# A change to a kernel

A Trainium2 kernel in raw Bass. Each change is traced through the code before it is run; then its result is given, and at the end why.

## The inputs

From the reference program:

~~~python
kernel_name = 'mk_adaln_d2_jaxref_r8_9cf02e'
~~~

The reference program's inputs, by name, type and shape:

~~~text
L0_attn_x: float32 [8, 256, 128]
L0_attn_wq: float32 [128, 8, 128]
L0_attn_wk: float32 [128, 8, 128]
L0_attn_wv: float32 [128, 8, 128]
L0_attn_wo: float32 [8, 128, 128]
L0_ffn_q_nw: float32 [255, 128]
L0_ffn_q_nb: float32 [255]
L0_ffn_q_w1: float32 [256, 128, 16]
L0_ffn_q_b1: float32 [256, 16]
L0_ffn_q_w2: float32 [256, 16, 128]
L0_ffn_q_b2: float32 [256, 128]
L0_ffn_k_nw: float32 [255, 128]
L0_ffn_k_nb: float32 [255]
L0_ffn_k_w1: float32 [256, 128, 16]
L0_ffn_k_b1: float32 [256, 16]
L0_ffn_k_w2: float32 [256, 16, 128]
L0_ffn_k_b2: float32 [256, 128]
L0_ffn_v_nw: float32 [255, 128]
L0_ffn_v_nb: float32 [255]
L0_ffn_v_w1: float32 [256, 128, 16]
L0_ffn_v_b1: float32 [256, 16]
L0_ffn_v_w2: float32 [256, 16, 128]
L0_ffn_v_b2: float32 [256, 128]
L0_ffn_f_nw: float32 [255, 128]
L0_ffn_f_nb: float32 [255]
L0_ffn_f_w1: float32 [256, 128, 16]
L0_ffn_f_b1: float32 [256, 16]
L0_ffn_f_w2: float32 [256, 16, 128]
L0_ffn_f_b2: float32 [256, 128]
L0_c: float32 [8, 128]
L0_wmod: float32 [128, 768]
L1_attn_W_in: float32 [128, 512]
L1_attn_conv_w: float32 [256, 4]
L1_attn_conv_b: float32 [256]
L1_attn_W_x: float32 [256, 96]
L1_attn_W_dt: float32 [64, 256]
L1_attn_b_dt: float32 [256]
L1_attn_A_log: float32 [256, 16]
L1_attn_D: float32 [256]
L1_attn_W_out: float32 [256, 128]
L1_ffn_Wqkv: float32 [6, 128, 3072]
L1_ffn_q_scale: float32 [6, 64]
L1_ffn_k_scale: float32 [6, 64]
L1_ffn_Wo: float32 [6, 1024, 128]
L1_ffn_ln_g: float32 [6, 128]
L1_ffn_ln_b: float32 [6, 128]
L1_ffn_W1: float32 [6, 128, 682]
L1_ffn_b1: float32 [6, 682]
L1_ffn_W2: float32 [6, 341, 128]
L1_ffn_b2: float32 [6, 128]
L1_c: float32 [8, 128]
L1_wmod: float32 [128, 768]
~~~

## The kernel

This version passes the check below. Parts that the changes do not touch are left out, as marked.

~~~python
import math
import numpy as np
import concourse.bass as bass
from concourse import mybir
from contextlib import ExitStack
F32 = mybir.dt.float32
BF16 = mybir.dt.bfloat16
ALU = mybir.AluOpType
ACT = mybir.ActivationFunctionType
AX = mybir.AxisListType
NB, T, D = 8, 256, 128
NT = T // 128
# ... lines 13 to 15 left out
DI, NS, DTR, KC = 256, 16, 64, 4
L1, H1, E1, W = 6, 16, 64, 32
EH = E1 // 2
FI = int(D * 4 * 2 / 3)
# ... lines 20 to 23 left out
    def __init__(self, sem, per, credit=0):
        self.sem, self.per, self.credit = sem, per, credit
    def at(self, it, k, lag=0):
        return it * self.per + (k + self.credit - lag)
# ... lines 28 to 30 left out
        self.filled = [ctx.enter_context(nc.semaphore(f"filled{b}")) for b in range(8)]
        self.drained = [ctx.enter_context(nc.semaphore(f"drained{b}")) for b in range(8)]
        self.base_filled, self.base_drained = [0] * 8, [0] * 8
class Jobs:
    def __init__(self, banks, plan, iterations):
        self.banks, self.iterations, self.at = banks, iterations, {}
# ... lines 37 to 42 left out
    def out(self, name):
        return self.banks.ps[:, self.at[name][0], :]
    def free(self, it, name):
        b, _, before = self.at[name]
        return self.banks.drained[b], it * self.nd[b] + (self.banks.base_drained[b] + before + 1)
    def filled(self, it, name):
        b, n, _ = self.at[name]
        return self.banks.filled[b], it * self.nf[b] + (self.banks.base_filled[b] + n)
    def sem_filled(self, name):
        return self.banks.filled[self.at[name][0]]
    def sem_drained(self, name):
        return self.banks.drained[self.at[name][0]]
# ... lines 55 to 58 left out
class Core:
    def __init__(self, nc, ctx, dram):
        self.nc, self.ctx, self.dram = nc, ctx, dram
        self.banks = Banks(nc, ctx)
# ... lines 63 to 69 left out
    def sb(self, ctx, name, shape, dt=F32):
        return ctx.enter_context(self.nc.sbuf_tensor(name, shape, dt))
    def sem(self, name):
        return self.ctx.enter_context(self.nc.semaphore(name))
# ... lines 74 to 77 left out
        self.c, self.jobs, self.name = core, jobs, name
        self.cent, self.sq, self.rs = cent, sq, rs
# ... lines 80 to 82 left out
        self.c.nc.tensor.matmul(self.jobs.out(self.name + "mean")[:, 0:T], self.c.mean_w[:, :], src,
                                               start=True, stop=True).then_inc(self.jobs.sem_filled(self.name + "mean"), 1)
# ... lines 85 to 89 left out
        self.c.nc.tensor.matmul(self.jobs.out(self.name + "var")[:, 0:T], self.c.mean_w[:, :],
                                               self.sq[:, :], start=True, stop=True).then_inc(self.jobs.sem_filled(self.name + "var"), 1)
# ... lines 92 to 95 left out
                                                         ALU.subtract).then_inc(self.jobs.sem_drained(self.name + "mean"), 1)
        dve.drain()
        dve.sem_inc(self.centered.sem, 1)
    def act_square(self, act, it, k=1):
        act.wait_ge(self.centered.sem, self.centered.at(it, k))
        self.c.nc.scalar.activation(self.sq[:, :], self.cent[:, :], ACT.Square).then_inc(self.squared.sem, 1)
    def act_root(self, act, it, k, sample=False):
        self.act_square(act, it, k)
        self.act_rsqrt(act, it, sample)
    def act_rsqrt(self, act, it, sample=False):
# ... lines 106 to 118 left out
        last = nc.scalar.activation(self.rs[:, :], self.rs[:, :], ACT.Exp, scale=-0.5)
        last.then_inc(self.jobs.sem_drained(self.name + "var"), 1)
        act.drain()
        act.sem_inc(self.scaled.sem, 1)
def cols(b):
    return bass.ds(b * T, T)
def spread(ap, n, at=1):
    shape = list(ap.shape)
    shape.insert(at, n)
    return ap.unsqueeze(at).broadcast_to(shape)
# ... lines 129 to 131 left out
        sb = lambda *a: core.sb(ctx, *a)
# ... lines 133 to 137 left out
        jobs = Jobs(core.banks, [("mod0", 0, 1), ("mod1", 1, 1)], 1)
# ... lines 139 to 191 left out
def attention0(core):
    nc, d = core.nc, core.dram
    with ExitStack() as ctx:
        sb = lambda *a: core.sb(ctx, *a)
        wq, wk, wv, wo = (sb(n, [128, H0 * D]) for n in ("wq0", "wk0", "wv0", "wo0"))
# ... lines 197 to 201 left out
        V = sb("V0", [128, NT, H0 * D])
        sq, a, bq, c, rq, qk = (sb(n + "0", [128, 2, 2 * T]) for n in ("sq", "a", "bq", "cq", "rq", "qkn"))
# ... lines 204 to 207 left out
        S = lambda n, per, credit=0: Count(core.sem("l0a_" + n), per, credit)
        centered, squared, scaled, h_ready = S("centered", 1), S("squared", 1), S("scaled", 1), S("h_ready", 1)
        V_ready, sq_ready, ab_ready, c_ready = S("V_ready", 4), S("sq_ready", H0), S("ab_ready", H0), S("c_ready", H0)
        rq_ready, qkn_ready = S("rq_ready", H0), S("qkn_ready", H0, 2)
        P_ready, P_masked = S("P_ready", H0, 2), S("P_masked", H0)
        rd_ready, o_ready = S("rd_ready", H0), S("o_ready", H0, 2)
# ... lines 214 to 224 left out
        jobs = Jobs(core.banks, plan, NB)
# ... lines 226 to 287 left out
                        last = nc.tensor.matmul(jobs.out("WO")[:, 0:T], wo[:, i * D:(i + 1) * D], oT[:, i, :],
                                                start=(i == 0), stop=(i == H0 - 1))
                    last.then_inc(jobs.sem_filled("WO"), 1)
# ... lines 291 to 398 left out
                    nc.vector.scalar_tensor_tensor(x[:, cols(b)], jobs.out("WO")[:, 0:T],
                                                                core.mod[0][:, 2, bass.ds(b, 1)], x[:, cols(b)],
                                                                ALU.mult, ALU.add).then_inc(jobs.sem_drained("WO"), 1)
# ... lines 402 to 406 left out
        sb = lambda *a: core.sb(ctx, *a)
# ... lines 408 to 410 left out
        self.w1 = [sb(f"w1_{n}", [128, NCH * 128]) for n in nets]
        self.b1 = [sb(f"b1_{n}", [128, NCH]) for n in nets]
        self.w2 = [sb(f"w2_{n}", [128, NCH * D]) for n in nets]
# ... lines 414 to 421 left out
def routed0(core):
# ... lines 423 to 426 left out
    with ExitStack() as ctx:
        sb = lambda *a: core.sb(ctx, *a)
        F = Routed(core, ctx, "f")
# ... lines 430 to 436 left out
        hid = sb("hid", [128, 4, 2 * T])
        qkv = sb("qkv1", [128, 3, T])
        V = sb("V1", [128, T])
        P, PT = sb("P1", [128, NT, T]), sb("PT1", [128, NT, T])
        mx, sm, rsm = (sb(n, [128, NT]) for n in ("mx1", "sm1", "rsm1"))
        S = lambda n, per, credit=0: Count(core.sem("l0f_" + n), per, credit)
# ... lines 443 to 445 left out
        qkv_ready, V_ready, mx_ready, e_ready, P_ready, PT_ready, y_ready = (
# ... lines 447 to 461 left out
        jobs = Jobs(core.banks, plan, NB)
# ... lines 463 to 465 left out
        with nc.Block() as block:
# ... lines 467 to 470 left out
            def _(pe):
# ... lines 472 to 481 left out
                def turn(b, i, g):
                    pe.wait_ge(*jobs.free(b, f"T{i}"))
                    for lt in range(2):
                        for t in range(NT):
                            last = nc.tensor.transpose(jobs.out(f"T{i}")[:, lt * T + t * 128:lt * T + (t + 1) * 128],
                                                       pb[:, g + t, lt * 128:(lt + 1) * 128], core.ident[:, :])
                    last.then_inc(jobs.sem_filled(f"T{i}"), 1)
# ... lines 489 to 544 left out
                        last = nc.tensor.matmul(jobs.out("S")[:, t * T:(t + 1) * T], qkv[:, 0, t * 128:(t + 1) * 128],
                                                qkv[:, 1, :], start=True, stop=True)
                    last.then_inc(jobs.sem_filled("S"), 1)
# ... lines 548 to 605 left out
                    last.then_inc(jobs.sem_drained("S"), 1)
# ... lines 607 to 631 left out
            def _(dve):
                dve.wait_ge(R.loads, R.total)
                def decide(b, ids, g):
# ... lines 635 to 641 left out
                    two = lambda t, n: t[:, 0:g, 0:2 * n].rearrange("p g (n two) -> p g n two", two=2)
# ... lines 643 to 690 left out
                    nc.vector.tensor_reduce(mx[:, :], jobs.out("S").rearrange("p (a b) -> p a b", a=NT), axis=AX.X, op=ALU.max)
# ... lines 692 to 715 left out
def mamba1(core):
    nc, d = core.nc, core.dram
    NG = NS // 2
    with ExitStack() as ctx:
        sb = lambda *a: core.sb(ctx, *a)
        win, wx, wdt, wout = sb("win", [128, 2 * DI]), sb("wx", [128, 2, 96]), sb("wdt", [64, DI]), sb("wout", [128, 2, D])
        cw, cb, bdt = sb("convw", [128, 2, KC]), sb("convb", [128, 2]), sb("bdt", [128, 2])
# ... lines 723 to 727 left out
        xc, xs, sres, u, e, dt, du, yy = (sb(n + "2", [128, 2, T]) for n in ("xc", "xs", "sres", "u", "e", "dt", "du", "yy"))
# ... lines 729 to 731 left out
        S = lambda n, per, credit=0: Count(core.sem("l1a_" + n), per, credit)
        centered, squared, scaled, h_ready = S("centered", 1), S("squared", 1), S("scaled", 1), S("h_ready", 1)
        xp_ready, conv_ready, xs_ready, xdbl_ready, u_ready, soft_ready = (
# ... lines 735 to 742 left out
        jobs = Jobs(core.banks, plan, NB)
# ... lines 744 to 746 left out
        with nc.Block() as block:
            @block.sync
            def _(sp):
                for dst, n in ((win[:, :], "win"), (wx[:, :, :], "wx"), (wdt[:, :], "wdt"), (wout[:, :, :], "wout"),
                               (cw[:, :, :], "convw"), (cb[:, :], "convb"), (bdt[:, :], "bdt"), (A[:, :, :], "A_log"),
                               (Dp[:, :], "Dp"), (sel[:, :], "sel")):
                    sp.dma_start(dst, d[n]).then_inc(loads, 16)
                sp.wait_ge(loads, 160)
# ... lines 755 to 761 left out
            def _(pe):
                pe.wait_ge(loads, 160)
                pe.sem_inc(hC_used.sem, hC_used.credit)
                with pe.Fori(0, NB) as b:
# ... lines 766 to 768 left out
                    for i in range(2):
# ... lines 770 to 774 left out
                        last.then_inc(jobs.sem_filled(f"X{i}"), 1)
                    pe.wait_ge(xs_ready.sem, xs_ready.at(b, 1))
# ... lines 777 to 779 left out
                    last.then_inc(jobs.sem_filled("XD"), 1)
# ... lines 781 to 785 left out
                    last.then_inc(jobs.sem_filled("DT"), 1)
                    for g in range(NG + 1):
                        if g < NG:
                            for name, at in ((f"B{g}", 0), (f"C{g}", NS)):
# ... lines 790 to 795 left out
                                last.then_inc(jobs.sem_filled(name), 1)
                        if g >= 1:
                            i = g - 1
                            pe.wait_ge(hC_ready.sem, hC_ready.at(b, i + 1))
                            for k in range(2):
                                if i == 0:
                                    pe.wait_ge(*jobs.free(b, f"Y{k}"))
# ... lines 803 to 805 left out
                                if i == NG - 1:
                                    last.then_inc(jobs.sem_filled(f"Y{k}"), 1)
# ... lines 808 to 815 left out
                    last.then_inc(jobs.sem_filled("OUT"), 1)
            @block.scalar
            def _(act):
# ... lines 819 to 825 left out
                with act.Fori(0, NB) as b:
                    norm.act_root(act, b, 1)
                    act.wait_ge(*jobs.filled(b, "X0"))
                    nc.scalar.activation(xp[:, :, KC - 1:], jobs.out("X0").rearrange("p (a b) -> p a b", a=2), ACT.Copy).then_inc(jobs.sem_drained("X0"), 1)
# ... lines 830 to 832 left out
                    nc.scalar.activation(flat(sres[:, :, :]), jobs.out("X1"), ACT.Silu).then_inc(jobs.sem_drained("X1"), 1)
# ... lines 834 to 836 left out
                    act.sem_inc(xs_ready.sem, 1)
                    act.preload_act_table_set("natural_log_exp_and_others")
                    act.wait_ge(*jobs.filled(b, "XD"))
                    nc.scalar.activation(xdbl[:, :], jobs.out("XD")[0:96, 0:T], ACT.Copy).then_inc(jobs.sem_drained("XD"), 1)
# ... lines 841 to 858 left out
            def _(dve):
                dve.wait_ge(loads, 160)
                dve.wait_ge(consts, 1)
                dve.sem_inc(hC_ready.sem, hC_ready.credit)
                with dve.Fori(0, NB) as b:
# ... lines 864 to 884 left out
                    last.then_inc(jobs.sem_drained("DT"), 1)
# ... lines 886 to 895 left out
                    for g in range(NG):
# ... lines 897 to 902 left out
                        last.then_inc(jobs.sem_drained(f"B{g}"), 1)
# ... lines 904 to 911 left out
                        last.then_inc(jobs.sem_drained(f"C{g}"), 1)
                        dve.drain()
                        dve.sem_inc(hC_ready.sem, 1)
                    for k in range(2):
                        dve.wait_ge(*jobs.filled(b, f"Y{k}"))
                        nc.vector.scalar_tensor_tensor(yy[:, k, :], xs[:, k, :], Dp[:, k:k + 1],
                                                                    jobs.out(f"Y{k}")[:, 0:T], ALU.mult, ALU.add).then_inc(jobs.sem_drained(f"Y{k}"), 1)
# ... lines 919 to 923 left out
                    nc.vector.scalar_tensor_tensor(x[:, cols(b)], jobs.out("OUT")[:, 0:T],
                                                                core.mod[1][:, 2, bass.ds(b, 1)], x[:, cols(b)],
                                                                ALU.mult, ALU.add).then_inc(jobs.sem_drained("OUT"), 1)
                    dve.drain()
        jobs.close()
def local1(core):
    nc, d = core.nc, core.dram
    N = L1 * NB
# ... lines 932 to 938 stand in the diff
        rot = sb("rot", [128, 4, NT, E1])
        tab = sb("tab", [128, L1, 4, NT, E1])
        wmask = sb("wmask", [128, NT, 2 * W])
# ... lines 942 to 948 stand in the diff
        ss = sb("ss3", [128, 2, H1])
        V = sb("V3", [128, NT, H1 * E1])
        qT = sb("qT3", [128, NT, H1 // 2, 128])
        kT = sb("kT3", [128, H1 // 2, W + T])
        z = sb("z3", [128, NT, H1, 2 * W])
        pc = sb("pc3", [128, H1, 2, W])
        band = sb("band", [128, NT, H1, 128])
# ... lines 956 to 958 left out
        gl, hid = sb("gl3", [128, FC, T]), sb("hid3", [128, FC, T])
        loads, consts = core.sem("l1f_loads"), core.sem("l1f_consts")
        S = lambda n, per, credit=0: Count(core.sem("l1f_" + n), per, credit)
# ... lines 962 to 965 left out
        with nc.Block() as block:
            @block.sync
            def _(sp):
                for dst, n in ((scales[:, :, :], "scales"), (rot[:, :, :, :], "rot"), (wmask[:, :, :], "wmask")):
                    sp.dma_start(dst, d[n]).then_inc(loads, 16)
                sp.wait_ge(loads, 48)
# ... lines 972 to 989 left out
            def _(dve):
# ... lines 991 to 994 left out
                with dve.Fori(0, NB) as b:
# ... lines 996 to 999 left out
                    nc.vector.tensor_scalar(Y[:, cols(b)], cent[:, :], core.mod[1][:, 4, bass.ds(b, 1)],
                                            core.mod[1][:, 3, bass.ds(b, 1)], ALU.mult, ALU.add)
                    dve.drain()
# ... lines 1003 to 1025 stand in the diff
        def every_iteration(eng, body):
            body(0, True, False, False)
# ... lines 1028 to 1031 left out
            body(N + 1, False, False, True)
        with nc.Block() as block:
# ... lines 1034 to 1046 stand in the diff
                            sp.wait_ge(used, l * NB + 1)
                        src, dst = d[n][bass.ds(l * 128, 128), :], dst[:, :] if len(dst.shape) == 2 else dst[:, :, :]
# ... lines 1049 to 1074 stand in the diff
                            for i in range(4):
                                src = qn[:, t, y, 8 * j + 2 * i:8 * j + 2 * i + 2, :, :].rearrange("p h s e -> p (h s e)")
                                last = nc.tensor.transpose(jobs.out(n)[:, i * 128:(i + 1) * 128], src, core.ident[:, :])
                            last.then_inc(jobs.sem_filled(n), 1)
                def scores(it, t):
                    for j in range(2):
                        pe.wait_ge(*jobs.free(it, f"S{t}.{j}"))
                        nc.tensor.matmul(jobs.out(f"S{t}.{j}"), ident_b[:, :], wmask_b[:, t, :, :], start=True, stop=False)
                    for i in range(H1):
                        j, m = i % 2, i // 2
                        p, n = 64 * j, f"S{t}.{j}"
                        for w in range(4):
                            k0 = t * 128 + w * W
                            last = nc.tensor.matmul(jobs.out(n)[w * W:(w + 1) * W, m * 64:(m + 1) * 64],
                                                    qT[p:p + 64, t, m, w * W:(w + 1) * W],
                                                    kT[p:p + 64, m, k0:k0 + 2 * W], start=False, stop=(m == H1 // 2 - 1),
                                                    tile_position=(p, w * W))
                        if i >= H1 - 2:
# ... lines 1093 to 1098 stand in the diff
                        pe.sem_inc(pe_steps, 1)
                        for i in range(8):
# ... lines 1101 to 1108 left out
                        last.then_inc(jobs.sem_filled(n), 1)
                def body(it, front, mid, late):
# ... lines 1111 to 1141 stand in the diff
                        for c_, (c0, cw) in enumerate(FCH):
                            name = f"F{c_}"
                            pe.wait_ge(*jobs.free(it, name))
                            for y in range(2):
                                last = nc.tensor.matmul(jobs.out(name)[0:cw, y * T:(y + 1) * T], w1[:, y * FI + c0:y * FI + c0 + cw],
                                                        cent[:, :], start=True, stop=True)
                            last.then_inc(jobs.sem_filled(name), 1)
# ... lines 1149 to 1156 stand in the diff
                        pe.wait_ge(V_ready.sem, V_ready.at(m, NT))
                        values(it, 0)
                    else:
                        skip(["O0.0", "O0.1"], it)
                    if late:
                        pe.wait_ge(*jobs.free(it, "OUT2"))
                        for c_, (c0, cw) in enumerate(FCH):
                            pe.wait_ge(hid_ready.sem, hid_ready.at(n, c_ + 1))
                            last = nc.tensor.matmul(jobs.out("OUT2")[:, 0:T], w2[0:cw, c_, :], hid[0:cw, c_, :],
                                                    start=(c_ == 0), stop=(c_ == FC - 1))
                        last.then_inc(jobs.sem_filled("OUT2"), 1)
                    else:
                        skip(["OUT2"], it)
                    if mid:
                        values(it, 1)
                        pe.wait_ge(mid_ok, m + 1)
                        pe.wait_ge(o_ready.sem, o_ready.at(m, NT))
                        pe.wait_ge(*jobs.free(it, "WO"))
                        for i in range(H1 // 2):
                            last = nc.tensor.matmul(jobs.out("WO")[:, 0:T], wo[:, i, :], oT[:, i, :],
                                                    start=(i == 0), stop=(i == H1 // 2 - 1))
# ... lines 1178 to 1189 stand in the diff
            def _(act):
                act.preload_act_table_set("natural_log_exp_and_others")
                act.sem_inc(t_ready.sem, t_ready.credit)
                def squares(it, t, y):
                    for s in range(2):
                        act.wait_ge(*jobs.filled(it, f"Z{t}.{y}.{s}"))
                        nc.scalar.activation(sq[:, y, :, s, :], heads_view(jobs.out(f"Z{t}.{y}.{s}")), ACT.Square)
                    act.drain()
                    act.sem_inc(sq_ready.sem, 1)
                def roots(it, t, y):
                    act.wait_ge(ss_ready.sem, ss_ready.at(it, 2 * t + y + 1))
                    nc.scalar.activation(ss[:, y, :], ss[:, y, :], ACT.Ln, scale=2.0 ** 16)
                    act.drain()
                    nc.scalar.activation(ss[:, y, :], ss[:, y, :], ACT.Exp, scale=-0.5,
                                         bias=core.eps[:, EPS_HALFLOG:EPS_HALFLOG + 1])
                    act.drain()
                    act.sem_inc(rn_ready.sem, 1)
                def turned(it, t):
                    for y in range(2):
                        for j in range(2):
                            n = f"T{t}.{y}.{j}"
                            act.wait_ge(*jobs.filled(it, n))
                            src = jobs.out(n).rearrange("p (a b) -> p a b", b=128)
                            dst = qT[:, t, 4 * j:4 * j + 4, :] if y == 0 else kT[:, 4 * j:4 * j + 4, W + t * 128:W + (t + 1) * 128]
                            nc.scalar.activation(dst, src, ACT.Copy).then_inc(jobs.sem_drained(n), 1)
                        act.drain()
                        act.sem_inc(t_ready.sem, 1)
                def exps(m, t):
                    act.wait_ge(z_ready.sem, z_ready.at(m, t + 1))
                    zt = z[:, t, :, :].rearrange("p a b -> p (a b)")
# ... lines 1220 to 1225 stand in the diff
                        nc.scalar.activation(V[:, t, j * 512:(j + 1) * 512], jobs.out(f"V{t}.{j}"), ACT.Copy).then_inc(jobs.sem_drained(f"V{t}.{j}"), 1)
                    act.drain()
                    act.sem_inc(V_ready.sem, 1)
                def take_outputs(it, t):
                    for j in range(2):
                        n = f"O{t}.{j}"
                        act.wait_ge(*jobs.filled(it, n))
                        nc.scalar.activation(oT[:, 4 * j:4 * j + 4, t * 128:(t + 1) * 128],
                                                          jobs.out(n).rearrange("p (a b) -> p a b", b=128), ACT.Copy).then_inc(jobs.sem_drained(n), 1)
                    act.drain()
# ... lines 1236 to 1254 stand in the diff
                            nc.scalar.activation(gl[0:cw, c_, :], jobs.out(f"F{c_}")[0:cw, T:2 * T], ACT.Gelu,
                                                 bias=par[0:cw, 3 + FC + c_:4 + FC + c_])
                            act.drain()
                            act.sem_inc(gl_ready.sem, 1)
# ... lines 1259 to 1288 stand in the diff
                    pool.drain()
                    pool.sem_inc(p_ready.sem, 1)
                def body(it, front, mid, late):
# ... lines 1292 to 1308 stand in the diff
                dve.drain()
                def shifted(dst, b):
                    nc.vector.tensor_scalar(dst[0:64, :], Y[0:64, cols(b)], 1.0, None, ALU.mult)
                    nc.vector.tensor_scalar(dst[64:128, 1:T], Y[64:128, bass.ds(b * T, T - 1)], 1.0, None, ALU.mult)
                    dve.drain()
                def rotary(it, t, y):
                    dve.wait_ge(sq_ready.sem, sq_ready.at(it, 2 * t + y + 1))
                    if type(it) is int:
                        l = it // NB
                        table = lambda j, s: tab[:, l, 2 * y + j, t, s * EH:(s + 1) * EH]
# ... lines 1319 to 1324 stand in the diff
                        last = nc.vector.tensor_tensor(bq[:, y, :, 1 - s, :], Zs, spread(table(1, 1 - s), H1), ALU.mult)
# ... lines 1326 to 1344 stand in the diff
                        dve.wait_ge(*jobs.filled(it, f"S{t}.{j}"))
                        nc.vector.tensor_reduce(mx[:, t, 8 * j:8 * j + 8], ps[j], axis=AX.X, op=ALU.max)
                    dve.drain()
                    for j in range(2):
                        nc.vector.tensor_tensor(z[:, t, 8 * j:8 * j + 8, :], ps[j],
                                                             spread(mx[:, t, 8 * j:8 * j + 8], 2 * W, 2), ALU.subtract).then_inc(jobs.sem_drained(f"S{t}.{j}"), 1)
                    dve.drain()
                    dve.sem_inc(z_ready.sem, 1)
                def sums(m, t):
                    dve.wait_ge(e_ready.sem, e_ready.at(m, t + 1))
                    nc.vector.tensor_reduce(sm[:, t, :], z[:, t, :, :], axis=AX.X, op=ALU.add)
                    dve.drain()
                    nc.vector.reciprocal(sm[:, t, :], sm[:, t, :])
                    dve.drain()
# ... lines 1359 to 1367 stand in the diff
                            nc.vector.tensor_copy(band[(w - 1) * W:w * W, t, :, rows], pc[rows, :, 0, :])
                        elif t:
                            nc.vector.tensor_copy(edge[96:128, :, :], pc[rows, :, 0, :])
                    dve.drain()
# ... lines 1372 to 1384 stand in the diff
                        nc.vector.tensor_tensor(cent[:, :], cent[:, :], lrs[:, :], ALU.mult)
                        dve.drain()
# ... lines 1387 to 1407 stand in the diff
                    if front:
# ... lines 1409 to 1439 stand in the diff
            @block.vector
            def _(dve):
# ... lines 1442 to 1445 left out
def store(core, out):
    nc = core.nc
    stored = core.sem("stored")
    with nc.Block() as block:
        @block.sync
        def _(sp):
            sp.dma_start(out, core.xT[:, :]).then_inc(stored, 16)
            sp.wait_ge(stored, 16)
# ... lines 1454 to 1456 left out
        core = Core(nc, ctx, dram)
# ... lines 1458 to 1467 left out
def layouts(v):
# ... lines 1469 to 1484 left out
    two = lambda w: w.reshape(2, 128, -1).transpose(1, 0, 2)
# ... lines 1486 to 1504 left out
def constants():
# ... lines 1506 to 1527 left out
    first = seen & ~((np.arange(128)[:, None] < W) & (j < W))
# ... lines 1529 to 1543 left out
~~~

## The check

Each version is built for the chip and then run in the instruction-level simulator with its race detector on. The run must end, and the outputs must be finite and agree with the reference within bounds. A version can fail by a data race, a semaphore race, a deadlock, NaN or inf, wrong values, a read of memory that it has not written, or a refusal by the build. The simulator fills memory that was never written with NaN and refuses most reads of bytes that still belong to an earlier tile. The race detector takes semaphore waits and drains, with what follows from them, as order. Queue order serves between TensorE's matmuls and transposes, except in the row-tile case below; on another engine it does not order a compute instruction's write after an earlier compute instruction's read, whatever the distance. It also counts as data races, when nothing orders them, two engines on one PSUM bank and 32-partition quadrant, reads included; two matmuls from different row tiles of one tiling mode into one bank and quadrant; and two Pool instructions in which different Q7 cores both read or both write the same 16 partitions, the cores being counted from each operand's start partition. A wait on an engine's compute instruction covers its earlier compute instructions. Most reads of SBUF or PSUM bytes last written under another tensor's name are refused, padding included.

## Change 1, to the kernel above

~~~diff
--- before.py
+++ after.py
@@ -932,7 +932,7 @@
     FC = len(FCH)
     with ExitStack() as ctx:
         sb = lambda *a: core.sb(ctx, *a)
-        wqkv, wo, w1, w2 = sb("wqkv", [128, 3 * H1 * E1]), sb("wo1", [128, H1 // 2, D]), sb("w1", [128, 2 * FI]), sb("w2", [128, FC, D])
+        wqk, wv, wo, w1, w2 = sb("wqk", [128, 2 * H1 * E1]), sb("wv1", [128, H1 * E1]), sb("wo1", [128, H1 // 2, D]), sb("w1", [128, 2 * FI]), sb("w2", [128, FC, D])
         NPAR = 3 + 2 * FC
         par = sb("par", [128, NPAR])
         scales = sb("scales", [128, 4, L1 * E1])
@@ -942,7 +942,7 @@
         wmask_b = sb("wmask_b", [128, NT, 8, 2 * W], BF16)
         ident_b = sb("ident_b", [128, 128], BF16)
         Y = sb("Y", [128, NB * T])
-        xs, xs2 = sb("xs3", [128, T]), sb("xs4", [128, T])
+        xs, xv, xs2 = sb("xs3", [128, T]), sb("xv3", [128, T]), sb("xs4", [128, T])
         cent, lsq, lrs = sb("cent3", [128, T]), sb("lsq3", [128, T]), sb("lrs3", [128, T])
         sq, a, bq, c = (sb(n + "3", [128, 2, H1, 2, EH]) for n in ("sq", "a", "bq", "c"))
         qn = sb("qn3", [128, NT, 2, H1, 2, EH])
@@ -1003,23 +1003,23 @@
         jobs0.close()
         FRONT, MID, LATE = range(3)
         w_loaded = core.sem("l1f_weights")
-        front_ok, mid_ok, late_ok = (core.sem(f"l1f_{n}_weights") for n in ("front", "mid", "late"))
+        front_ok, values_ok, mid_ok, late_ok = (core.sem(f"l1f_{n}_weights") for n in ("front", "values", "mid", "late"))
         pe_steps = core.sem("l1f_pe_steps")
-        qkv_used, wo_used, w1_used, w2_used = (core.sem("l1f_" + n) for n in ("wqkv_used", "wo_used", "w1_used", "w2_used"))
-        xs_ready, xs2_ready, V_ready = S("xs", 1), S("xs2", 1), S("V", NT)
-        sq_ready, ab_ready, c_ready, ss_ready, rn_ready = S("sq", 2 * NT), S("ab", 2 * NT), S("c", 2 * NT), S("ss", 2 * NT), S("rn", 2 * NT)
+        qk_used, wv_used, wo_used, w1_used, w2_used = (core.sem(f"l1f_{n}_used") for n in ("wqk", "wv", "wo", "w1", "w2"))
+        xs_ready, xv_ready, xs2_ready, V_ready = S("xs", 1), S("xv", 1), S("xs2", 1), S("V", NT)
+        sq_ready, ab_ready, c_ready, ss_ready, rn_ready = S("sq", 2 * NT), S("ab", 2 * NT), S("c", 2 * NT, 2), S("ss", 2 * NT), S("rn", 2 * NT)
         qn_ready, t_ready = S("qn", 2 * NT, 2), S("turned", 2 * NT, 2 * NT)
         z_ready, e_ready, rs_ready, p_ready, band_ready = (S(n, NT) for n in ("z", "exps", "sums", "p", "band"))
-        o_ready = S("o", NT)
+        o_ready, pc_ready, band2_ready = S("o", NT), S("pc", NT), S("band2", NT, 1)
         centered, squared, scaled, xn_ready = S("centered", 1), S("squared", 1), S("scaled", 1), S("xn", 1)
         gl_ready, hid_ready = S("gl", FC), S("hid", FC)
-        Z = lambda t: [(FRONT, f"Z{t}.{y}.{s}", 2 * y + s) for y in range(2) for s in range(2)]
-        Tn = lambda t, banks: [(FRONT, f"T{t}.{y}.{j}", banks[2 * y + j]) for y in range(2) for j in range(2)]
+        Z = lambda t, banks: [(FRONT, f"Z{t}.{y}.{s}", banks[2 * y + s]) for y in range(2) for s in range(2)]
+        Tn = lambda part, t, banks: [(part, f"T{t}.{y}.{j}", banks[2 * y + j]) for y in range(2) for j in range(2)]
         two = lambda part, n, b0, b1: [(part, n + ".0", b0), (part, n + ".1", b1)]
-        order = (Z(0) + [(LATE, "mean", 4)] + two(MID, "S0", 5, 6) + [(LATE, "var", 4)] + two(MID, "S1", 7, 4)
-                 + [(LATE, "F0", 5), (LATE, "F1", 6), (LATE, "F2", 3)] + Z(1) + Tn(0, (7, 4, 5, 6))
-                 + two(MID, "O0", 7, 4) + [(LATE, "OUT2", 5)] + two(MID, "O1", 6, 5) + [(MID, "WO", 7)]
-                 + two(FRONT, "V0", 0, 1) + two(FRONT, "V1", 2, 3) + Tn(1, (4, 5, 6, 7)))
+        order = (two(MID, "S0", 5, 4) + [(LATE, "mean", 6)] + Z(0, (0, 1, 2, 7)) + [(LATE, "var", 6)] + Tn(MID, 1, (3, 5, 4, 6))
+                 + two(MID, "S1", 3, 5) + two(MID, "V0", 4, 6) + two(MID, "V1", 0, 1)
+                 + [(LATE, "F0", 2), (LATE, "F1", 7), (LATE, "F2", 4)] + Z(1, (0, 1, 6, 3)) + Tn(FRONT, 0, (5, 2, 7, 4))
+                 + two(MID, "O0", 5, 2) + [(LATE, "OUT2", 4)] + two(MID, "O1", 7, 0) + [(MID, "WO", 1)])
         jobs = Jobs(core.banks, [(n, b, 1) for _, n, b in order], N + 2)
         norm = Norm(core, jobs, "", cent, lsq, lrs, centered, squared, scaled)
         heads_view = lambda ap: ap.rearrange("p (h e) -> p h e", e=EH)
@@ -1034,13 +1034,18 @@
             @block.sync
             def _(sp):
                 with sp.Fori(0, L1) as l:
-                    sp.wait_ge(qkv_used, l * NB + 1)
-                    sp.dma_start(wqkv[:, :], d["wqkv"][bass.ds(l * 128, 128), :]).then_inc(w_loaded, 16)
-                    sp.wait_ge(w_loaded, l * 80 + 16)
+                    row = bass.ds(l * 128, 128)
+                    sp.wait_ge(qk_used, l * NB + 1)
+                    sp.dma_start(wqk[:, :], d["wqkv"][row, 0:2 * H1 * E1]).then_inc(w_loaded, 16)
+                    sp.wait_ge(w_loaded, l * 96 + 16)
                     sp.sem_inc(front_ok, NB)
+                    sp.wait_ge(wv_used, l * NB + 1)
+                    sp.dma_start(wv[:, :], d["wqkv"][row, 2 * H1 * E1:3 * H1 * E1]).then_inc(w_loaded, 16)
+                    sp.wait_ge(w_loaded, l * 96 + 32)
+                    sp.sem_inc(values_ok, NB)
                     sp.wait_ge(wo_used, l * NB + 1)
-                    sp.dma_start(wo[:, :, :], d["wo1"][bass.ds(l * 128, 128), :].rearrange("p (a b) -> p a b", b=D)).then_inc(w_loaded, 16)
-                    sp.wait_ge(w_loaded, l * 80 + 32)
+                    sp.dma_start(wo[:, :, :], d["wo1"][row, :].rearrange("p (a b) -> p a b", b=D)).then_inc(w_loaded, 16)
+                    sp.wait_ge(w_loaded, l * 96 + 48)
                     sp.sem_inc(mid_ok, NB)
                     for dst, n, used in ((w1, "w1", w1_used), (w2, "w2", w2_used), (par, "params", None)):
                         if used is not None:
@@ -1049,26 +1054,25 @@
                         if len(dst.shape) == 3:
                             src = src.rearrange("p (a b) -> p a b", b=D)
                         sp.dma_start(dst, src).then_inc(w_loaded, 16)
-                    sp.wait_ge(w_loaded, l * 80 + 80)
+                    sp.wait_ge(w_loaded, l * 96 + 96)
                     sp.sem_inc(late_ok, NB)
             @block.tensor
             def _(pe):
-                for used in (qkv_used, wo_used, w1_used, w2_used):
+                for used in (qk_used, wv_used, wo_used, w1_used, w2_used):
                     pe.sem_inc(used, 1)
                 def skip(part, it):
                     pe.drain()
                     for _, n, b in [o for o in order if o[1] in part]:
                         pe.sem_inc(core.banks.filled[b], 1)
                         pe.sem_inc(core.banks.drained[b], 1)
-                def project(it, names, t, first):
-                    tok = xs[:, t * 128:(t + 1) * 128]
+                def project(it, names, tok, w):
                     for j, n in enumerate(names):
                         pe.wait_ge(*jobs.free(it, n))
-                        nc.tensor.matmul(jobs.out(n), tok, wqkv[:, (first + j) * 512:(first + j + 1) * 512],
-                                                   start=True, stop=True).then_inc(jobs.sem_filled(n), 1)
-                def turn(it, t):
+                        nc.tensor.matmul(jobs.out(n), tok, w[:, j * 512:(j + 1) * 512],
+                                         start=True, stop=True).then_inc(jobs.sem_filled(n), 1)
+                def turn(it, t, step):
                     for y in range(2):
-                        pe.wait_ge(qn_ready.sem, qn_ready.at(it, 2 * t + y + 1))
+                        pe.wait_ge(qn_ready.sem, qn_ready.at(step, 2 * t + y + 1))
                         for j in range(2):
                             n = f"T{t}.{y}.{j}"
                             pe.wait_ge(*jobs.free(it, n))
@@ -1093,6 +1097,7 @@
                             last.then_inc(jobs.sem_filled(n), 1)
                 def values(it, t):
                     pe.wait_ge(band_ready.sem, band_ready.at(it - 1, t + 1))
+                    pe.wait_ge(band2_ready.sem, band2_ready.at(it - 1, t + 1))
                     for j in range(2):
                         n = f"O{t}.{j}"
                         pe.wait_ge(*jobs.free(it, n))
@@ -1111,31 +1116,37 @@
                     m, n = it - 1, it - 2
                     Zs = lambda t: [f"Z{t}.{y}.{s}" for y in range(2) for s in range(2)]
                     Ts = lambda t: [f"T{t}.{y}.{s}" for y in range(2) for s in range(2)]
-                    if front:
-                        pe.wait_ge(front_ok, it + 1)
-                        pe.wait_ge(xs_ready.sem, xs_ready.at(it, 1))
-                        project(it, Zs(0), 0, 0)
+                    if mid:
+                        pe.wait_ge(t_ready.sem, t_ready.at(m, NT))
+                        scores(it, 0)
                     else:
-                        skip(Zs(0), it)
+                        skip(["S0.0", "S0.1"], it)
                     if late:
                         pe.wait_ge(xs2_ready.sem, xs2_ready.at(n, 1))
                         norm.pe_mean(pe, it, xs2[:, :])
                     else:
                         skip(["mean"], it)
-                    if mid:
-                        pe.wait_ge(t_ready.sem, t_ready.at(m, 2 * NT))
-                        scores(it, 0)
+                    if front:
+                        pe.wait_ge(front_ok, it + 1)
+                        pe.wait_ge(xs_ready.sem, xs_ready.at(it, 1))
+                        project(it, Zs(0), xs[:, 0:128], wqk)
                     else:
-                        skip(["S0.0", "S0.1"], it)
+                        skip(Zs(0), it)
                     if late:
                         pe.wait_ge(squared.sem, squared.at(n, 1))
                         norm.pe_var_ready(pe, it)
                     else:
                         skip(["var"], it)
                     if mid:
+                        turn(it, 1, m)
+                        pe.wait_ge(t_ready.sem, t_ready.at(m, 2 * NT))
                         scores(it, 1)
+                        pe.wait_ge(values_ok, m + 1)
+                        pe.wait_ge(xv_ready.sem, xv_ready.at(m, 1))
+                        for t in range(NT):
+                            project(it, [f"V{t}.0", f"V{t}.1"], xv[:, t * 128:(t + 1) * 128], wv)
                     else:
-                        skip(["S1.0", "S1.1"], it)
+                        skip(Ts(1) + ["S1.0", "S1.1", "V0.0", "V0.1", "V1.0", "V1.1"], it)
                     if late:
                         pe.wait_ge(late_ok, n + 1)
                         pe.wait_ge(xn_ready.sem, xn_ready.at(n, 1))
@@ -1149,8 +1160,8 @@
                     else:
                         skip(["F0", "F1", "F2"], it)
                     if front:
-                        project(it, Zs(1), 1, 0)
-                        turn(it, 0)
+                        project(it, Zs(1), xs[:, 128:T], wqk)
+                        turn(it, 0, it)
                     else:
                         skip(Zs(1) + Ts(0), it)
                     if mid:
@@ -1178,12 +1189,6 @@
                         last.then_inc(jobs.sem_filled("WO"), 1)
                     else:
                         skip(["O1.0", "O1.1", "WO"], it)
-                    if front:
-                        project(it, ["V0.0", "V0.1"], 0, 4)
-                        project(it, ["V1.0", "V1.1"], 1, 4)
-                        turn(it, 1)
-                    else:
-                        skip(["V0.0", "V0.1", "V1.0", "V1.1"] + Ts(1), it)
                 every_iteration(pe, body)
                 pe.wait_ge(pe_steps, 2 * NT * N)
             @block.scalar
@@ -1220,6 +1225,14 @@
                     nc.scalar.activation(zt, zt, ACT.Exp)
                     act.drain()
                     act.sem_inc(e_ready.sem, 1)
+                def scatter(m, t):
+                    act.wait_ge(pc_ready.sem, pc_ready.at(m, t + 1))
+                    for w in (2, 3):
+                        rows = slice(w * W, (w + 1) * W)
+                        nc.scalar.activation(band[rows, t, :, rows], pc[rows, :, 1, :], ACT.Copy)
+                        nc.scalar.activation(band[(w - 1) * W:w * W, t, :, rows], pc[rows, :, 0, :], ACT.Copy)
+                    act.drain()
+                    act.sem_inc(band2_ready.sem, 1)
                 def take_values(it, t):
                     for j in range(2):
                         act.wait_ge(*jobs.filled(it, f"V{t}.{j}"))
@@ -1236,19 +1249,26 @@
                     act.sem_inc(o_ready.sem, 1)
                 def body(it, front, mid, late):
                     m, n = it - 1, it - 2
-                    if front:
-                        squares(it, 0, 0)
-                        squares(it, 0, 1)
-                        roots(it, 0, 0)
+                    if mid:
+                        exps(m, 0)
                     if late:
                         norm.act_square(act, n)
                     if front:
-                        roots(it, 0, 1)
+                        squares(it, 0, 0)
+                    if mid:
+                        turned(it, 1)
                     if late:
                         norm.act_rsqrt(act, it)
+                    if front:
+                        squares(it, 0, 1)
+                        roots(it, 0, 0)
+                        roots(it, 0, 1)
                     if mid:
-                        exps(m, 0)
+                        take_values(it, 0)
+                        take_values(it, 1)
+                        act.sem_inc(wv_used, 1)
                         exps(m, 1)
+                        scatter(m, 0)
                     if late:
                         for c_, (c0, cw) in enumerate(FCH):
                             act.wait_ge(*jobs.filled(it, f"F{c_}"))
@@ -1259,30 +1279,34 @@
                         act.preload_act_table_set("natural_log_exp_and_others")
                     if front:
                         squares(it, 1, 0)
+                        squares(it, 1, 1)
+                        act.sem_inc(qk_used, 1)
                         turned(it, 0)
-                        squares(it, 1, 1)
                         roots(it, 1, 0)
                     if mid:
+                        scatter(m, 1)
                         take_outputs(it, 0)
+                        take_outputs(it, 1)
                     if front:
                         roots(it, 1, 1)
-                    if mid:
-                        take_outputs(it, 1)
-                    if front:
-                        take_values(it, 0)
-                        take_values(it, 1)
-                        act.sem_inc(qkv_used, 1)
-                        turned(it, 1)
                 every_iteration(act, body)
             @block.gpsimd
             def _(pool):
+                pool.sem_inc(c_ready.sem, c_ready.credit)
+                pool.sem_inc(qn_ready.sem, qn_ready.credit)
                 def rotary_sum(it, t, y):
                     pool.wait_ge(ab_ready.sem, ab_ready.at(it, 2 * t + y + 1))
-                    pool.wait_ge(qn_ready.sem, qn_ready.at(it, 2 * t + y + 1, 2))
                     f = lambda q: q[:, y, :, :, :].rearrange("p h s e -> p (h s e)")
                     nc.gpsimd.tensor_tensor(f(c), f(a), f(bq), ALU.add)
                     pool.drain()
                     pool.sem_inc(c_ready.sem, 1)
+                def unit(it, t, y):
+                    pool.wait_ge(rn_ready.sem, rn_ready.at(it, 2 * t + y + 1))
+                    pool.wait_ge(t_ready.sem, t_ready.at(it, 2 * t + y + 1, 2 * NT))
+                    nc.gpsimd.tensor_tensor(qn[:, t, y, :, :, :].rearrange("p h s e -> p h (s e)"),
+                                            c[:, y, :, :, :].rearrange("p h s e -> p h (s e)"), spread(ss[:, y, :], E1, 2), ALU.mult)
+                    pool.drain()
+                    pool.sem_inc(qn_ready.sem, 1)
                 def by_sum(m, t):
                     pool.wait_ge(rs_ready.sem, rs_ready.at(m, t + 1))
                     nc.gpsimd.tensor_tensor(z[:, t, :, :], z[:, t, :, :], spread(sm[:, t, :], 2 * W, 2), ALU.mult)
@@ -1292,17 +1316,27 @@
                     m = it - 1
                     if front:
                         rotary_sum(it, 0, 0)
-                        rotary_sum(it, 0, 1)
+                        unit(it, 0, 0)
                     if mid:
                         by_sum(m, 0)
+                    if front:
+                        rotary_sum(it, 0, 1)
+                        unit(it, 0, 1)
+                    if mid:
+                        pool.wait_ge(*jobs.filled(it, "V1.1"))
+                    if front:
+                        pool.wait_ge(xs_ready.sem, xs_ready.at(it, 1))
+                        nc.gpsimd.tensor_copy(xv[:, :], xs[:, :]).then_inc(xv_ready.sem, 1)
+                    if mid:
                         by_sum(m, 1)
                     if front:
                         rotary_sum(it, 1, 0)
+                        unit(it, 1, 0)
                         rotary_sum(it, 1, 1)
+                        unit(it, 1, 1)
                 every_iteration(pool, body)
             @block.vector
             def _(dve):
-                dve.sem_inc(qn_ready.sem, qn_ready.credit)
                 for l in range(L1):
                     for j in range(4):
                         nc.vector.tensor_tensor(tab[:, l, j, :, :], rot[:, j, :, :], spread(scales[:, j, l * E1:(l + 1) * E1], NT), ALU.mult)
@@ -1319,6 +1353,7 @@
                     else:
                         flat = tab[:, :, :, :, :].rearrange("p l j t e -> p (l j t e)")
                         table = lambda j, s: flat[:, bass.ds((it // NB) * (4 * NT * E1) + ((2 * y + j) * NT + t) * E1 + s * EH, EH)]
+                    dve.wait_ge(c_ready.sem, c_ready.at(it, 2 * t + y + 1, 2))
                     for s in range(2):
                         Zs = heads_view(jobs.out(f"Z{t}.{y}.{s}"))
                         nc.vector.tensor_tensor(a[:, y, :, s, :], Zs, spread(table(0, s), H1), ALU.mult)
@@ -1326,19 +1361,12 @@
                         last.then_inc(jobs.sem_drained(f"Z{t}.{y}.{s}"), 1)
                     dve.drain()
                     dve.sem_inc(ab_ready.sem, 1)
+                    dve.wait_ge(qn_ready.sem, qn_ready.at(it, 2 * t + y + 1, 2))
                     nc.vector.tensor_reduce(ss[:, y, :], sq[:, y, :, :, :].rearrange("p h s e -> p h (s e)"), axis=AX.X, op=ALU.add)
                     dve.drain()
                     nc.vector.tensor_scalar(ss[:, y, :], ss[:, y, :], 1e-24, None, ALU.max)
                     dve.drain()
                     dve.sem_inc(ss_ready.sem, 1)
-                def unit(it, t, y):
-                    dve.wait_ge(c_ready.sem, c_ready.at(it, 2 * t + y + 1))
-                    dve.wait_ge(rn_ready.sem, rn_ready.at(it, 2 * t + y + 1))
-                    dve.wait_ge(t_ready.sem, t_ready.at(it, 2 * t + y + 1, 2 * NT))
-                    nc.vector.tensor_tensor(qn[:, t, y, :, :, :].rearrange("p h s e -> p h (s e)"),
-                                            c[:, y, :, :, :].rearrange("p h s e -> p h (s e)"), spread(ss[:, y, :], E1, 2), ALU.mult)
-                    dve.drain()
-                    dve.sem_inc(qn_ready.sem, 1)
                 def less_maximum(it, t):
                     ps = [jobs.out(f"S{t}.{j}").rearrange("p (h k) -> p h k", h=8) for j in range(2)]
                     for j in range(2):
@@ -1359,9 +1387,11 @@
                     dve.sem_inc(rs_ready.sem, 1)
                 def place(m, t):
                     dve.wait_ge(p_ready.sem, p_ready.at(m, t + 1))
+                    dve.wait_ge(band2_ready.sem, band2_ready.at(m, t + 1, 1))
                     nc.vector.transpose(pc[:, :, :, :].rearrange("p h s k -> p (h s k)"), z[:, t, :, :].rearrange("p h k -> p (h k)"))
                     dve.drain()
-                    for w in range(4):
+                    dve.sem_inc(pc_ready.sem, 1)
+                    for w in (0, 1):
                         rows = slice(w * W, (w + 1) * W)
                         nc.vector.tensor_copy(band[rows, t, :, rows], pc[rows, :, 1, :])
                         if w:
@@ -1372,13 +1402,14 @@
                     dve.sem_inc(band_ready.sem, 1)
                 def body(it, front, mid, late):
                     m, n = it - 1, it - 2
-                    if front:
-                        rotary(it, 0, 0)
+                    if mid:
+                        less_maximum(it, 0)
                     if late:
                         norm.dve_center(dve, it, xs2[:, :])
                     if front:
-                        rotary(it, 0, 1)
-                        unit(it, 0, 0)
+                        rotary(it, 0, 0)
+                    if mid:
+                        sums(m, 0)
                     if late:
                         dve.wait_ge(late_ok, n + 1)
                         dve.wait_ge(scaled.sem, scaled.at(n, 1))
@@ -1387,21 +1418,18 @@
                         nc.vector.tensor_scalar(cent[:, :], cent[:, :], par[:, 0:1], par[:, 1:2], ALU.mult, ALU.add)
                         dve.drain()
                         dve.sem_inc(xn_ready.sem, 1)
+                    if front:
+                        rotary(it, 0, 1)
                     if mid:
-                        less_maximum(it, 0)
-                    if front:
-                        unit(it, 0, 1)
-                    if mid:
-                        sums(m, 0)
                         less_maximum(it, 1)
                         place(m, 0)
                         sums(m, 1)
                     if late:
                         for c_, (c0, cw) in enumerate(FCH):
                             dve.wait_ge(gl_ready.sem, gl_ready.at(n, c_ + 1))
-                            last = nc.vector.scalar_tensor_tensor(hid[0:cw, c_, :], jobs.out(f"F{c_}")[0:cw, 0:T], par[0:cw, 3 + c_:4 + c_],
-                                                                  gl[0:cw, c_, :], ALU.add, ALU.mult)
-                            last.then_inc(jobs.sem_drained(f"F{c_}"), 1)
+                            nc.vector.scalar_tensor_tensor(hid[0:cw, c_, :], jobs.out(f"F{c_}")[0:cw, 0:T], par[0:cw, 3 + c_:4 + c_],
+                                                           gl[0:cw, c_, :], ALU.add, ALU.mult)\
+                                .then_inc(jobs.sem_drained(f"F{c_}"), 1)
                             dve.drain()
                             dve.sem_inc(hid_ready.sem, 1)
                         dve.sem_inc(w1_used, 1)
@@ -1409,31 +1437,30 @@
                         rotary(it, 1, 0)
                     if mid:
                         place(m, 1)
+                    if front:
+                        rotary(it, 1, 1)
+                        dve.wait_ge(xv_ready.sem, xv_ready.at(it, 1))
+                        shifted(xs, (it + 1) % NB)
+                        dve.sem_inc(xs_ready.sem, 1)
                     if late:
+                        b = n % NB
                         dve.wait_ge(*jobs.filled(it, "OUT2"))
-                        b = n % NB
                         nc.vector.scalar_tensor_tensor(Y[:, cols(b)], jobs.out("OUT2")[:, 0:T], par[:, 2:3], Y[:, cols(b)],
-                                                                    ALU.add, ALU.add).then_inc(jobs.sem_drained("OUT2"), 1)
+                                                       ALU.add, ALU.add).then_inc(jobs.sem_drained("OUT2"), 1)
                         dve.drain()
                         dve.sem_inc(w2_used, 1)
-                    if front:
-                        rotary(it, 1, 1)
-                        unit(it, 1, 0)
-                        unit(it, 1, 1)
                     if mid:
                         b = m % NB
                         dve.wait_ge(*jobs.filled(it, "WO"))
-                        nc.vector.tensor_tensor(Y[:, cols(b)], jobs.out("WO")[:, 0:T], Y[:, cols(b)], ALU.add).then_inc(jobs.sem_drained("WO"), 1)
+                        nc.vector.tensor_tensor(Y[:, cols(b)], jobs.out("WO")[:, 0:T], Y[:, cols(b)], ALU.add)\
+                            .then_inc(jobs.sem_drained("WO"), 1)
                         dve.drain()
                         dve.sem_inc(wo_used, 1)
                         shifted(xs2, b)
                         dve.sem_inc(xs2_ready.sem, 1)
-                    if front:
-                        dve.wait_ge(*jobs.filled(it, "V1.1"))
-                        shifted(xs, (it + 1) % NB)
-                        dve.sem_inc(xs_ready.sem, 1)
                 shifted(xs, 0)
                 dve.sem_inc(xs_ready.sem, 1)
+                dve.sem_inc(band2_ready.sem, band2_ready.credit)
                 every_iteration(dve, body)
         jobs.close()
         with nc.Block() as block:
~~~

### Trace

1. Hunks in order.
- Buffers: `wqkv` splits into `wqk` (2048 columns) and `wv` (1024); `xv3` [128, 256] is new.
- Semaphores: `values_ok`, `wv_used`, `xv`, `pc` and `band2` (credit 1) are new; `c` gains credit 2.
- Plan: all eight banks are reassigned. T1, V0 and V1 move from FRONT to MID.
- SP: six DMAs per layer, so thresholds go from 80 to 96, and there is a separate `wv` load.
- PE: `project` takes a token and a weight, `turn` takes a step, `values` also waits for `band2_ready`, and the body is reordered.
- ACT: `scatter` is added, and `turned(it, 1)` and `take_values` move into mid blocks.
- Pool: `unit` moves here from DVE; the copy `xs` to `xv` is added.
- DVE: `rotary` gains two waits, `place` handles w = 0 and 1 only, and the body is reordered.

2. Space and weights. 2048 + 1024 columns equal the old 3072, and `xv3` adds 1 KiB per partition, so growth is small. Column ranges `0:2048` and `2048:3072` match the old chunk indices 0 to 3 and 4 to 5. The DMAs per layer are wqk, wv, wo, w1, w2 and par: 6 × 16 = 96, with waits at 16, 32, 48 and 96. The counts agree.

3. Can SP reload weights too early? `qk_used` rises after `squares(it, 1, 1)`, which waited for the last Z bank. The Trainium skill's TensorE page says matmuls complete in program order, so every Z matmul has finished reading `wqk`. `wv_used` rises after `take_values(it, 1)`. For l = 1 the waits are for 9: `qk_used` reaches it in it = 7, `wv_used` in it = 8 (m = 7). It = 8 needs only the new `front_ok` and the old `values_ok`, `mid_ok` and `late_ok`, so SP itself closes no cycle.

4. Is `xv` sound? Pool copies after `xs_ready.at(it, 1)` and, when mid holds, after `jobs.filled(it, "V1.1")`, so the readers of the old `xv` are done. PE reads after `xv_ready.at(m, 1)`. DVE rewrites `xs` only after `xv_ready.at(it, 1)`, and `rotary(it, 1, 1)` before it follows the last Z matmul through `sq_ready`. The line `dve.wait_ge(xv_ready.sem, xv_ready.at(it, 1))` closes this.

5. Are the credits right? `c_ready.at(0, 1, 2)` = 0 + 1 + 2 - 2 = 1, and Pool supplied 2. `qn_ready.at(0, 1, 2)` = 1, also with 2 supplied. For it = 1, t = 0, y = 0 both need 5 = 2 + 3, hence `rotary_sum` or `unit` of (0, 1, 0), the previous user of slot y = 0. For `t_ready`: credit 4, then 6 after `turned(0, 0)`, 8 after `turned(1, 1)`. `scores(1, 0)` needs at(0, 2) = 6 and `scores(1, 1)` needs at(0, 4) = 8. They match.

6. Is `kT` overwritten while read? `scores(it, 0)` reads columns 0 to 159; `turned(it, 1)` writes 160 to 287. `turned(it, 0)` writes 32 to 159 after T0 is filled, and PE issues T0 after both `scores`. In-order matmul completion closes it.

7. `band2`: `place(m, t)` needs 2m + t + 1, that is, the previous scatter done, before it rewrites `pc`. `values` needs 2m + t + 2, its own scatter. Both agree with one ACT increment per tile.

8. Does PE's order match the plan? PE: S0, mean, Z0, var, T1, S1, V0, V1, F, Z1, T0, O0, OUT2, O1, WO. The list `order` reads the same. By bank, the plan gives:
- bank 3: T1.0.0, S1.0, Z1.1.1
- bank 4: S0.1, T1.1.0, V0.0, F2, T0.1.1, OUT2
- bank 5: S0.0, T1.0.1, S1.1, T0.0.0, O0.0
- bank 6: mean, var, T1.1.1, V0.1, Z1.1.0

9. First trip, it = 0: front only. `skip` feeds mean, var, T1, S1, V0 and V1. A skipped V1.0 bumps `drained[0]` while Z0.0.0 is pending, but Z1.0.0 waits for the sum of both, so nothing passes early. Z0, Z1 and T0 run, and ACT drains T0.

10. It = 1: front and mid. mean and var are skipped, so bank 6 has both drains when `turn(1, 1, 0)` reaches T1.1.1. T1.0.1 and T1.1.0 need S0.0 and S0.1, which DVE drains first in `less_maximum(1, 0)`. ACT drains T1 in `turned(1, 1)`, which then lets S1 and V0 go. This trip completes.

11. It = 2: the first trip with late. Bank 6 now has real jobs mean and var before T1.1.1. PE in `turn` executes `pe.wait_ge(*jobs.free(it, n))` for T1.1.1. `free` returns `it * self.nd[b] + (... base_drained[b] + before + 1)`, with nd = 5 and before = 2: it needs base + 13. The initial 1 in that formula is the opening free count, whose origin is in omitted lines, but it = 0 could not start without it.

12. Who supplies the var drain? In `act_rsqrt`: `last.then_inc(self.jobs.sem_drained(self.name + "var"), 1)`. Up to then bank 6 holds base + 1 + 10 + 1 (mean, from DVE's centring) = base + 12, one short.

13. Where is `act_rsqrt` on ACT? The new body reads: `exps(m, 0)`; `norm.act_square(act, n)`; `squares(it, 0, 0)`; `turned(it, 1)`; and only then `norm.act_rsqrt(act, it)`. `turned(it, 1)` at y = 1, j = 1 executes `act.wait_ge(*jobs.filled(it, n))` with n = T1.1.1.

14. Could another fill satisfy that wait? All increments of `filled[6]` come from PE: mean, var, then T1.1.1. PE stands at the free wait before the T1.1.1 transposes, so the third never arrives. Could another engine supply the missing `drained[6]`? V0.1 and Z1.1.0 come later on PE, and no `skip` covers bank 6 in this trip. The cycle is ACT waits for T1.1.1 filled, PE waits for var drained, and var's drain sits behind ACT's wait. Engine queues issue in order, so ACT cannot step past. DVE then also stops at `scaled.at(n, 1)`.

15. Remaining places, briefly. Pool's operands for `unit` and the copy are all SBUF, never PSUM, so they are legal. ACT's scatter reads and writes SBUF from quadrant starts. DVE's `shifted(xs, ...)` reads `Y` columns whose last writes were followed by a drain. No earlier race shows in trips 0 and 1.

16. Weighing: one fault, present on every schedule at it = 2, where mid and late first coexist. Nothing seen fails before it. The forecast is a hang with PE at bank 6 and ACT in `turned`.

Verdict before the run: it deadlocks (chance of passing: 3 in 100).

### Result

The version deadlocked.

~~~text
DeadlockException: Deadlock detected!
simulate(): machine quiescent with 15 timeline(s) still parked — deadlock:
  Core 0: ACT waits for PE, PE waits for ACT.
  The program has branches, so an instruction said to be still to come may never run.
  Core 0: ACT is stuck at I-5044 (Activation, kernel.py:1219): filled6 (Sem106) is 156 and must be >= 157. PE I-4103 (Matmult, kernel.py:83) adds 1 on each pass of its loop, and PE is stuck in that loop at I-4159; 14 more instructions would add to it.
  Core 0: PE is stuck at I-4159 (Matmult, kernel.py:1081): drained6 (Sem114) is 156 and must be >= 157. ACT I-5044 (Activation, kernel.py:1219) would add 1, but ACT is stuck at it; 14 more instructions would add to it.
  Core 0: SP is stuck at I-6288 (FusedRegOps, just before kernel.py:1039): l1f_wqk_used (Sem185) is 3 and mu
~~~

## Trying a fix

Steps 11 to 14 found this fault. ACT's wait for filled6 at 157 is T1.1.1's fill; PE's wait for drained6 at 157 lacks var's drain. Both stand at 156, and `act_rsqrt`, which supplies that drain, must precede `turned(it, 1)`.

~~~diff
--- before.py
+++ after.py
@@ -1256,8 +1256,8 @@
                     if front:
                         squares(it, 0, 0)
+                    if late:
+                        norm.act_rsqrt(act, it)
                     if mid:
                         turned(it, 1)
-                    if late:
-                        norm.act_rsqrt(act, it)
                     if front:
                         squares(it, 0, 1)
~~~

PE issues var before T1, and var needs only mean's drain and `act_square`, both reachable before `turned`. The root then frees bank 6 for T1.1.1. No count or space changes. Walking the rest of a full trip finds `take_values`, `scatter` and `roots` fed in order. The remaining risk is a race in the new Pool and ACT sharing that the deadlock hid; it seems smaller than the evidence for a pass. Chance of passing: 84 in 100.

The patched version passed the check.

The pass confirms that this swap of two calls ends the deadlock and that no second fault stood behind it in the check; the patched version was not run on a chip. It cures the fault. The four T1 copies on ACT now stand behind the root. "var needs only mean's drain and `act_square`" is false: `project(it, Zs(0), xs[:, 0:128], wqk)` and its waits precede var on PE.

## Why change 1 failed

The rule comes from the code: a wait must not stand on its engine's queue ahead of an increment that it indirectly needs. In the passing kernel `turned(it, 1)` was the last call of the ACT body, after `norm.act_rsqrt`, and `var` was on bank 4 while `T1.1.1` was on bank 7. The Trainium skill's strict FIFO for ScalarE means that a chip would hang too (not run).

The trace in hindsight. The forecast was right, by the true cause. Steps 11 to 14 decided it and hold. The message confirms the bank and both waits, and `l1f_wqk_used` at 3, one initial increment plus trips 0 and 1, confirms trip 2. Step 11 rested the initial free count on left-out lines, and the value 156 agrees with it. The failing run left the later-trip claims of steps 3 to 7 unreached; the patched version ran through those trips and passed, which agrees with them.

To carry over. When PSUM jobs are given new banks and an engine's calls are reordered, check for each bank, in each kind of trip (here above all the first with all stages active), that the drain of the previous job does not stand on its engine's queue behind a wait for the next job, or for anything else that can come only after that drain.
